# A change to a kernel

A Trainium2 kernel in raw Bass. Each change is traced through the code before it is run; then its result is given, and at the end why.

## The inputs

From the reference program:

~~~python
kernel_name = 'mk_vit_tower_cls_d1_tok_img4096_r4_869221'
~~~

The reference program's inputs, by name, type and shape:

~~~text
x: float32 [32, 128, 64, 2]
cls_tok: float32 [1, 1, 1024]
L0_tok_log_dt: float32 [128]
L0_tok_B: float32 [128, 64, 2]
L0_tok_inv_A_real: float32 [128, 64]
L0_tok_A_imag: float32 [128, 64]
L0_attn_Wq: float32 [1024, 1024]
L0_attn_Wk: float32 [256, 1024]
L0_attn_Wv: float32 [256, 1024]
L0_attn_Wo: float32 [1024, 1024]
L0_ffn_w: float32 [1024, 1024]
L0_ffn_b: float32 [1024]
~~~

## The kernel

This version passes the check below. Parts that the changes do not touch are left out, as marked.

~~~python
from contextlib import ExitStack
from dataclasses import dataclass
import math
from typing import Any
import numpy as np
import concourse.bass as bass
from concourse import mybir
F32 = mybir.dt.float32
F32R = mybir.dt.float32r
BF16 = mybir.dt.bfloat16
I32 = mybir.dt.int32
ALU = mybir.AluOpType
ACT = mybir.ActivationFunctionType
AX = mybir.AxisListType
P = 128
NB = 32
NH = 128
NS = 64
L = 1024
JB = 8
PB = L // JB
HEADS, HKV, DH = 32, 8, 32
GQ = HEADS // HKV
HALVES = HEADS // 16
EC = L // P
KV = HKV * DH
QKV = L + 2 * KV
NBLK = QKV // 512
# ... lines 29 to 34 left out
NCP = NH // CP
# ... lines 36 to 71 left out
def shifted(tile, k):
    m, p = tile
    q = p + k
    return m + q // 2, q % 2
def number(tile):
    return 2 * tile[0] + tile[1]
def nth(tile):
    return number(tile) + 1
def fixed(tile):
    return isinstance(tile[0], int)
def at(tile, n):
    return fixed(tile) and number(tile) == n
def exists(tile, count):
    return not fixed(tile) or 0 <= number(tile) < count
def has_rows(tile):
    return not fixed(tile) or -1 <= number(tile) < NB
def last_rows(tile):
    return at(tile, -1)
def at_least(eng, sem, value):
    if isinstance(value, int) and value <= 0:
        return
    eng.wait_ge(sem, value)
def columns(shape, dtype):
    return int(np.prod(shape)) * mybir.dt.size(dtype) // 4
ARENA = 52016
W_BLOCK = 2 * EC * BK
MIX = (
# ... lines 99 to 111 left out
MIX_LOOP = (("yb", 8192, (2, CP, PB), F32), ("ho", 44096, (2, CH, 2 * PB), F32), ("cls_sb", 48192, (L,), F32))
WEIGHTS = tuple((f"w_{part}{b}", W_BLOCK * b + EC * BK * i, (EC, BK), F32R)
                for b in range(NBLK) for i, part in enumerate(("hi", "lo")))
RAW = (("raw2", 31808, (4, L), F32), ("raw1", 35904, (4, L), F32), ("raw0", 40000, (4, L), F32))
W_PREP = (("w_raw", 36928, (4, L), F32), ("wq", 50496, (2, L), BF16))
ATTENTION = (
    ("xT_hi", 24576, (2, EC, P + 2), F32R), ("xT_lo", 26656, (2, EC, P + 2), F32R),
    ("hbuf", 28736, (2, L), F32), ("xn", 30784, (L,), F32), ("sm", 31808, (2, GQ, P), F32),
    ("qT", 32832, (HALVES, GQ, P), F32), ("kT", 33856, (2, HALVES, P), F32), ("v_sb", 34368, (2, KV), F32),
# ... lines 121 to 127 stand in the diff
    ("ya", 6144, (2, L), F32), ("wo_hi", 8192, (EC, L), F32R), ("wo_lo", 16384, (EC, L), F32R),
    ("cT_hi", 24576, (2, EC, P), F32R), ("cT_lo", 26624, (2, EC, P), F32R), ("ctx_in", 28736, (2, L), F32),
    ("h_in0", 30784, (L,), F32), ("bias_sb", 32832, (L,), F32),
# ... lines 131 to 135 left out
def overlaid(nc, ctx, *layouts):
    tensors = {}
    for i, layout in enumerate(layouts):
        with ExitStack() as placed:
            end = 0
            for name, first, shape, dtype in layout:
                assert first >= end and first % 8 == 0, name
                if first > end:
                    placed.enter_context(nc.sbuf_tensor(f"gap{i}_{end}", [P, first - end], F32))
# ... lines 145 to 147 left out
    ctx.enter_context(nc.sbuf_tensor("arena", [P, ARENA], F32))
    return tensors
def overlaid_banks(nc, ctx, *layouts):
# ... lines 151 to 155 left out
    ctx.enter_context(nc.psum_tensor("banks", [P, 8, BK], F32))
# ... lines 157 to 177 left out
def mix_stage(nc, ctx, x, log_dt, B, inv_A, A_im, consts, h_dram, sbuf, psum, cst, ident_b, half_c, less_magic,
# ... lines 179 to 181 left out
    def sem(name):
        return ctx.enter_context(nc.semaphore("mix_" + name))
    def block_of(slot):
        return 2 * (slot % (JB // 2)) + slot // (JB // 2)
    xin, yb, ho = sbuf["xin"], sbuf["yb"], sbuf["ho"]
# ... lines 187 to 194 left out
    ps = [psum[f"mix_ps{i}"] for i in range(OUT_BANKS)]
    g_ps = psum["mix_g"]
    ident = cst[:, C_ID:C_ID + P]
# ... lines 198 to 209 left out
    turned = sem("turned")
# ... lines 211 to 226 left out
    def sync(sp, load_cls, load_last_rows):
        sp.dma_start(o["x"][:, 0:NS], inv_A).then_inc(in_loaded, 16)
        sp.dma_start(o["x"][:, NS:NS + 1], log_dt.rearrange("(h a) -> h a", a=1)).then_inc(in_loaded, 16)
        sp.dma_start(aim[:], A_im).then_inc(in_loaded, 16)
        sp.dma_start(cst[:], consts[:, 0:C_KEEP]).then_inc(cst_loaded, 16)
        sp.dma_start(cst_mix[:], consts[:, C_KEEP:C_ALL]).then_inc(cst_loaded, 16)
        for r in range(XR):
            sp.dma_start(xin[:, 4 * r:4 * r + 4], x[4 * r:4 * r + 4].rearrange("c h n r -> h c n r")
                         ).then_inc(x_loaded[r], 16)
        sp.dma_start(bin_[:], B).then_inc(b_loaded, 16)
        load_next(sp)
        for k in range(NCP):
            for half in range(2):
                if (k, half) == (0, 1):
                    sp.wait_ge(products, 1)
                    load_cls(sp)
                sp.wait_ge(rows_out, unit(k, half, PAIRS))
                if (k, half) == (NCP - 1, 1):
                    load_last_rows(sp, ho[:, half, CH - 1, :], range(0, 2))
                for j in range(JB // 2):
                    h0 = k * CP + half * CH
                    sp.dma_start(h_dram[0:NB, h0:h0 + CH, 2 * j * PB:2 * (j + 1) * PB],
                                 ho[NB * j:NB * j + NB, half, :, :]).then_inc(rows_stored[half], 16)
# ... lines 250 to 278 left out
        for r, (kind, i) in enumerate(TURNS):
# ... lines 280 to 387 left out
    def vector(v):
# ... lines 389 to 393 left out
        V = nc.vector
# ... lines 395 to 498 left out
        for k in range(1, NCP):
            coefficients(k, 0)
            powers(k)
            if k + 1 < NCP:
# ... lines 503 to 511 stand in the diff
    TAIL = (-1, 1)
    def sem(name):
        return ctx.enter_context(nc.semaphore("att_" + name))
# ... lines 515 to 517 left out
    ident = cst[:, C_ID:C_ID + P]
    cls_sb, w_raw, wq, wq8 = sbuf["cls_sb"], sbuf["w_raw"], sbuf["wq"], sbuf["wq8"]
    xT_hi, xT_lo, hbuf, xn, sm = sbuf["xT_hi"], sbuf["xT_lo"], sbuf["hbuf"], sbuf["xn"], sbuf["sm"]
# ... lines 521 to 530 stand in the diff
    h_end_in = sem("h_end_in")
    v0_out = shared["v0_out"]
# ... lines 533 to 537 left out
    turned = sem("turned")
    hi_done = sem("hi_done")
    lo_done = sem("lo_done")
    ROUNDS = [("w", i) for i in range(EC)] + [("x", i) for i in range(XROUNDS)] + \
             [("w", i) for i in range(EC, NBLK * EC)]
    R_MIX, R_ALL = EC, len(ROUNDS)
# ... lines 544 to 549 left out
    quantised = sem("quantised")
    w_turned = sem("w_turned")
    w_stored = sem("w_stored")
    scales_out = shared["scales_out"]
# ... lines 554 to 556 left out
    rstd_ready = sem("rstd_ready")
    xn_ready = sem("xn_ready")
    x_turned = sem("x_turned")
    x_hi = sem("x_hi")
    x_lo = sem("x_lo")
    projected = sem("projected")
    v_stored = shared["v_stored"]
    rot_ready = sem("rot_ready")
    rope_ready = shared["rope_ready"]
# ... lines 566 to 568 left out
    q_stored = sem("q_stored")
    scored = sem("scored")
    masked = shared["masked"]
    negmax_ready = sem("negmax_ready")
    exp_done = sem("exp_done")
# ... lines 574 to 582 stand in the diff
    rest_out = shared["rest_out"]
    def group_at(t, s, lag):
        return (shifted(t, -1), s - lag) if s >= lag else (shifted(t, -2), s - lag + STEPS)
    def rounds_at(t, s):
        if at(t, -2):
            return {0: range(8, 12), 2: range(12, 14), 5: range(14, 16), 7: range(16, 18)}.get(s, ())
        if at(t, -1) and s < 4:
# ... lines 590 to 596 stand in the diff
        if at(t, -1):
            return {5: 0}.get(s)
# ... lines 599 to 612 left out
        return ()
    def wo_rounds_at(t, s):
# ... lines 615 to 621 stand in the diff
        body((0, 0))
        body((0, 1))
# ... lines 624 to 632 left out
    def load_cls(sp):
        sp.dma_start(cls_sb[:], cls.rearrange("a b e -> (a b) e").to_broadcast([P, L])).then_inc(cls_in, 16)
    def load_last_rows(eng, rows, parts):
        eng.wait_ge(rows_out, 8 * NCP)
# ... lines 637 to 648 stand in the diff
                         .rearrange("a t e -> (a t) e"), ctxo[:, half, :]).then_inc(ctx_stored[half], 16)
        def store_ml(b):
            sp.wait_ge(exp_done, STEPS * number(b) + STEPS)
            sp.dma_start(ml_dram[bass.ds(number(b), 1)], ml[P - 1:P, b[1]].rearrange("p s h -> p (s h)")
                         ).then_inc(ml_stored[b[1]], 16)
        def load_w_pair(i):
            if i < 2:
                sp.wait_ge(turned, R_RAW1)
# ... lines 657 to 665 stand in the diff
                sp.dma_start(h_dram[NB, NB:P], cls.rearrange("a b e -> (a b) e").to_broadcast([P - NB, L])
                             ).then_inc(rest_out, 16)
                sp.dma_start(h_dram[NB, 0:NB], h_dram[0:NB, P - 1, :]).then_inc(rest_out, 16)
# ... lines 669 to 690 stand in the diff
            sp.wait_ge(h_stored[half], 16 * JB // 2 * NCP)
        iterations(sp, body)
    def gpsimd(pool):
        G = nc.gpsimd
# ... lines 695 to 697 left out
        def rope_sum(t, blk):
            cols = KV if blk == 0 else BK
            rows = slice(0, NB if last_rows(t) else P)
# ... lines 701 to 703 left out
            elif blk == 0:
                at_least(pool, k_turned, number(t))
                dst = rsk[:]
            else:
# ... lines 708 to 713 stand in the diff
            G.tensor_tensor(pr[:, g % 4], pr[:, g % 4], ri[:, g % 2, :].unsqueeze(2).to_broadcast([P, GQ, P]),
                            ALU.mult).then_inc(p_ready, 1)
        def save_ctx(b, half):
            pool.wait_ge(ctx_ready, 2 * number(b) + half + 1)
            G.tensor_copy(c_end[:, GQ * half:GQ * half + GQ, bass.ds(number(b), 1)],
                          ctxo[:, half, :].rearrange("p (q k) -> p q k", q=GQ)[:, :, P - 1:P]
                          ).then_inc(ctx_saved, 1)
        def body(t):
# ... lines 722 to 729 stand in the diff
                if s == 1 and has_rows(b):
# ... lines 731 to 744 stand in the diff
    def pe_round(pe, r):
        kind, i = ROUNDS[r]
        if r == 0:
            pe.wait_ge(products, 2 * NCP)
# ... lines 749 to 757 left out
        bank = ps[r % 4 + (4 if r < R_MIX else 0)]
# ... lines 759 to 763 left out
    def tensor(pe, turn_wo, project_first):
        PARTS = ((xT_hi, w_hi), (xT_hi, w_lo), (xT_lo, w_hi))
        def project(t, n0, n1):
            for n in range(n0, n1):
# ... lines 768 to 785 left out
                mm = nc.tensor.matmul(bank[:], x_part[:, t[1], e, tok:tok + P], w_part[blk][:, e, :],
                                      start=(r == 0), stop=(r == EC * 3 - 1))
                if r == EC * 3 - 1:
                    mm.then_inc(projected, 1)
        def turn_k(t):
# ... lines 791 to 797 stand in the diff
            mm.then_inc(k_turned, 1)
# ... lines 799 to 805 stand in the diff
                    pe.wait_ge(x_lo, 2 * nth(b) + 4)
            else:
                pe.wait_ge(q_stored, 2 * u + 1)
            for q in range(GQ):
                mm = nc.tensor.transpose(Y_BANK[:, q * P:(q + 1) * P], rsq[:, q * P:(q + 1) * P], ident)
            mm.then_inc(q_turned, 1)
# ... lines 812 to 818 stand in the diff
                                         xn[:, (4 * r + q) * P:(4 * r + q + 1) * P], ident)
            mm.then_inc(x_turned, 1)
        def turn_w(u):
            pe.wait_ge(quantised, u + 1)
# ... lines 823 to 831 left out
            for i in range(EC):
                mm = nc.tensor.transpose(bank[:, i * P:(i + 1) * P], wq[:, u % 2, i * P:(i + 1) * P], ident_b[:])
            mm.then_inc(w_turned, 1)
        def scores(b, half):
            at_least(pe, masked, STEPS * number(b) + 4 * half)
            pe.wait_ge(q_stored, 2 * number(b) + half + 1)
            pe.wait_ge(k_stored, number(b) + 1)
            if at(b, 0) and half == 0:
                pe.wait_ge(w_stored, 6)
            for q in range(GQ):
                for j in range(4):
                    rows = slice(DH * j, DH * (j + 1))
# ... lines 844 to 900 stand in the diff
                    turn_w(u)
                if has_rows(t):
# ... lines 903 to 911 left out
    def act_round(act, r):
        kind, i = ROUNDS[r]
# ... lines 914 to 916 left out
        bank = ps[r % 4 + (4 if r < R_MIX else 0)]
        if kind == "x":
            nc.scalar.copy(xT_hi[:, :, 4 * i:4 * i + 4, 0],
                           bank[:].rearrange("p (c k) -> p c k", c=4)[:, :, 0].unsqueeze(1)
# ... lines 921 to 927 stand in the diff
                           ).then_inc(k_stored, 1)
        def store_q(t, half):
            act.wait_ge(q_turned, 2 * number(t) + half + 1)
            nc.scalar.copy(qT[:, half], Y_BANK[:].rearrange("p (q k) -> p q k", q=GQ)).then_inc(q_stored, 1)
# ... lines 932 to 939 left out
            a.then_inc(exp_done, 1)
        def split_x(n, r):
# ... lines 942 to 959 stand in the diff
            nc.scalar.activation(wq[:, u % 2, :], w_raw[:, u % 4, :], ACT.Identity, bias=less_magic[:]
                                 ).then_inc(quantised, 1)
# ... lines 962 to 965 left out
        def body(t):
            b, c, n = shifted(t, -1), shifted(t, -2), shifted(t, 1)
            for s in range(STEPS):
# ... lines 969 to 994 stand in the diff
                    store_w(u)
                for u in w_quantise_at(t, s):
# ... lines 997 to 1001 left out
    def vector(v, lower_wo, split_first):
        V = nc.vector
        def lower_round(r):
            kind, i = ROUNDS[r]
# ... lines 1006 to 1015 left out
        def statistics(n):
# ... lines 1017 to 1021 left out
            rows = slice(0, NB if last_rows(n) else P)
            for q in range(2):
                V.bn_stats(st[rows, q, :], hbuf[rows, n[1], q * BK:(q + 1) * BK]).then_inc(stats, 1)
            v.wait_ge(stats, 2 * u + 2)
            V.memset(gate[:], 0.0)
# ... lines 1027 to 1039 stand in the diff
            v.wait_ge(x_hi, 2 * nth(n) + r + 1)
            V.tensor_tensor(xT_lo[:, n[1], 4 * r:4 * r + 4, 1:WHOLE],
                            x_bank(n, r)[:].rearrange("p (c k) -> p c k", c=4),
                            xT_hi[:, n[1], 4 * r:4 * r + 4, 1:WHOLE].bitcast(F32), ALU.subtract
                            ).then_inc(x_lo, 1)
        def rotate(t, blk):
# ... lines 1046 to 1048 left out
            rows = slice(0, P)
            if last_rows(t):
                cos, sin = (C_EK, C_EK + DH) if blk == 0 else (C_EQ, C_EQ + DH)
                rows = slice(0, NB)
            count = rows.stop
            bank = PROJ[(t[1] + blk) % 2][rows, 0:heads * DH].rearrange("p (h d) -> p h d", d=DH)
# ... lines 1055 to 1061 left out
            V.tensor_tensor(b[:, :, 0:hd], bank[:, :, hd:DH],
                            cst[rows, sin:sin + hd].unsqueeze(1).to_broadcast([count, heads, hd]), ALU.mult)
# ... lines 1064 to 1078 stand in the diff
            at_least(v, exp_done, n - 1)
            V.tensor_tensor(sm[:, g % 2], S_BANK[g % 4][:].rearrange("p (q k) -> p q k", q=GQ),
# ... lines 1081 to 1107 left out
        def body(t):
            b, n = shifted(t, -1), shifted(t, 1)
            for s in range(STEPS):
# ... lines 1111 to 1116 stand in the diff
                if exists(d, NB):
                    mask(d, g)
# ... lines 1119 to 1122 left out
                    lower_round(r)
                if s == 1 and has_rows(n):
# ... lines 1125 to 1134 stand in the diff
                if i is not None:
                    round_w(i)
# ... lines 1137 to 1168 left out
def ffn_stage(nc, ctx, bias, h_dram, ctx_dram, tail_dram, v0_dram, scale_dram, ml_dram, out, sbuf, psum, cst, ident_b, half_c,
# ... lines 1170 to 1173 left out
    def sem(name):
        return ctx.enter_context(nc.semaphore("ffn_" + name))
    wo_raw, wo_hi, wo_lo, wq8 = sbuf["wo_raw"], sbuf["wo_hi"], sbuf["wo_lo"], sbuf["wq8"]
    w_scale, bias_sb, ctx_in = sbuf["w_scale"], sbuf["bias_sb"], sbuf["ctx_in"]
    h_in = [sbuf["h_in0"], sbuf["h_in1"]]
    cT_hi, cT_lo, h1, hb, xn, xr = sbuf["cT_hi"], sbuf["cT_lo"], sbuf["h1"], sbuf["hb"], sbuf["f_xn"], sbuf["xr"]
    ya, yo, xq, xqT = sbuf["ya"], sbuf["yo"], sbuf["xq"], sbuf["xqT"]
    prod, ctx_end, c_end = sbuf["prod"], sbuf["ctx_end"], sbuf["c_end"]
    q_end, k_end, v_end = sbuf["q_end"], sbuf["k_end"], sbuf["v_end"]
    ml_end, s_end, nm_end, e_end, w_end = sbuf["ml_end"], sbuf["s_end"], sbuf["nm_end"], sbuf["e_end"], sbuf["w_end"]
    st, mv, ve, rstd, gate, xm, xs, xi = small_sb
    ident = cst[:, C_ID:C_ID + P]
    C_BANK = [psum["ffn_c0"], psum["ffn_c1"]]
    Y_BANK = [psum["ffn_y0"], psum["ffn_y1"]]
    O_BANK = [psum["ffn_o0"], psum["ffn_o1"]]
# ... lines 1189 to 1195 left out
    h_loaded = [sem(f"h_loaded{i}") for i in range(2)]
# ... lines 1197 to 1205 left out
    rstd_ready = sem("rstd_ready")
# ... lines 1207 to 1219 left out
    c_end_turned = sem("c_end_turned")
    end_link = sem("end_link")
# ... lines 1222 to 1228 stand in the diff
    def last_rows(t):
        return at(t, NB)
# ... lines 1231 to 1244 left out
    def load_ctx(sp, n):
        if not fixed(n) or number(n) >= 2:
            sp.wait_ge(c_lo, 2 * number(n) - 2)
        if not last_rows(n):
            for half in range(2):
                sp.wait_ge(ctx_stored[half], 16 * (number(n) + 1))
        src = tail_dram if last_rows(n) else ctx_dram[bass.ds(number(n), 1)].rearrange("a t e -> (a t) e")
        sp.dma_start(ctx_in[:, n[1], :], src).then_inc(ctx_loaded[n[1]], 16)
    def load_h(sp, n):
        if not fixed(n) or number(n) >= 2:
            sp.wait_ge(resid, 2 * number(n) - 2)
        sp.dma_start(h_in[n[1]][:], h_dram[bass.ds(number(n), 1)].rearrange("a t e -> (a t) e")
                     ).then_inc(h_loaded[n[1]], 16)
# ... lines 1258 to 1266 stand in the diff
        sp.dma_start(w_scale[:], scale_dram.to_broadcast([P, L])).then_inc(scales_in, 16)
        sp.wait_ge(scored, 2 * NB)
        sp.dma_start(bias_sb[:], bias.rearrange("(a o) -> a o", a=1).to_broadcast([P, L])).then_inc(bias_in, 16)
    def sync(sp):
        def store(c):
            sp.wait_ge(out_ready, number(c) + 1)
            if last_rows(c):
                for p in range(2):
                    sp.wait_ge(out_stored[p], 16 * NB // 2)
                sp.dma_start(out[:, P, :], yo[0:NB, c[1], :]).then_inc(out_stored[c[1]], 16)
                sp.dma_start(out[:, 0, :], yo[NB:2 * NB, c[1], :]).then_inc(out_stored[c[1]], 16)
            else:
                sp.dma_start(out[bass.ds(number(c), 1), 1:P + 1, :].rearrange("a t e -> (a t) e"),
                             yo[:, c[1], :]).then_inc(out_stored[c[1]], 16)
        def body(t):
            if exists(shifted(t, 2), NT):
                load_ctx(sp, shifted(t, 2))
            if exists(shifted(t, 1), NT) and not at(t, 0):
                load_h(sp, shifted(t, 1))
            if exists(shifted(t, -2), NT):
                store(shifted(t, -2))
            if at(t, 2):
                sp.wait_ge(v0_out, 16)
                for q in range(GQ):
                    sp.dma_start(tail_dram[NB:P].rearrange("t (g q d) -> t g q d", g=HKV, q=GQ)[:, :, q, :],
                                 v0_dram.rearrange("o (g d) -> o g d", g=HKV).to_broadcast([P - NB, HKV, DH])
                                 ).then_inc(rest_out, 16)
            if at(t, 3):
# ... lines 1295 to 1300 stand in the diff
        iterations(sp, body)
        for p in range(2):
            sp.wait_ge(out_stored[p], 16 * ((NT + 1 - p) // 2 + (p == NB % 2)))
# ... lines 1304 to 1384 left out
    def tensor(pe):
# ... lines 1386 to 1412 left out
        def body(t):
# ... lines 1414 to 1425 left out
            if exists(c, NT):
                dense_layer(c, 0)
# ... lines 1428 to 1434 stand in the diff
        def body(t):
            c, n = shifted(t, -1), shifted(t, 1)
            if exists(n, NT) and not last_rows(n):
                upper_ctx(act, n)
            if exists(c, NT):
                act.wait_ge(xq_turned, number(c) + 1)
                nc.scalar.copy(xqT[:, c[1], :, :].rearrange("p c k -> p (c k)"), psb[:]).then_inc(xq_stored, 1)
            if last_rows(n):
                upper_ctx(act, n)
            if at(t, 1):
                act.wait_ge(end_args, 1)
                nc.scalar.activation(e_end[0:NB], w_end[0:NB], ACT.Exp).then_inc(end_exp, 1)
        iterations(act, body)
    def vector(v):
        V = nc.vector
# ... lines 1450 to 1561 left out
    return Engines(sync, gpsimd, tensor, scalar, vector), load_first, load_scales, turn_wo, project_first, copy_wo, lower_wo, \
        upper_first, lower_first
# ... lines 1564 to 1569 stand in the diff
    scale_dram = nc.dram_tensor("w_scales", (1, L), F32, kind="Internal").ap()
    with ExitStack() as ctx:
        sbuf = overlaid(nc, ctx, MIX, MIX_LOOP, WEIGHTS, RAW, W_PREP, ATTENTION, WO_RAW, FFN)
        psum = overlaid_banks(
# ... lines 1574 to 1578 left out
        def sb(name, shape, dt=F32):
            return ctx.enter_context(nc.sbuf_tensor(name, [P] + list(shape), dt))
        def sem(name):
            return ctx.enter_context(nc.semaphore(name))
        cst = sb("cst", (C_KEEP,))
        ident_b = sb("ident_b", (P,), BF16)
        half_c = sb("half_c", (1,))
        less_magic = sb("less_magic", (1,))
        att_small = (sb("ml", (2, 2, HEADS)), sb("ri", (2, GQ)), sb("st", (2, 6)), sb("mv", (2,)), sb("ve", (1,)),
                     sb("rstd", (1,)), sb("gate", (1,)), sb("wmax", (EC,)), sb("wsc", (EC,)), sb("winv", (EC,)))
        ffn_small = (sb("ffn_st", (2, 6)), sb("ffn_mv", (2,)), sb("ffn_ve", (1,)), sb("ffn_rstd", (1,)),
                     sb("ffn_gate", (1,)), sb("xm", (1,)), sb("xs", (2, 1)), sb("xi", (1,)))
        raw_in = [sem(f"raw_in{i}") for i in range(NBLK)]
        wo_in = [sem(f"wo_in{i}") for i in range(2)]
        h_stored = [sem(f"h_stored{i}") for i in range(2)]
# ... lines 1594 to 1602 stand in the diff
            sp.dma_start(raw0[:, 0:2, :], Wk.rearrange("(t p) e -> p t e", p=P)).then_inc(raw_in[0], 16)
            sp.dma_start(raw0[:, 2:4, :], Wv.rearrange("(t p) e -> p t e", p=P)).then_inc(raw_in[0], 16)
# ... lines 1605 to 1609 left out
        def load_wo(sp):
            for b in range(2):
                sp.dma_start(sbuf["wo_raw"][:, 4 * b:4 * b + 4, :],
                             Wo[b * BK:(b + 1) * BK, :].rearrange("(t p) f -> p t f", p=P)).then_inc(wo_in[b], 16)
        def load_w(sp, rows, i):
            return sp.dma_start(rows, w[2 * i * P:2 * (i + 1) * P, :].rearrange("(t p) i -> p t i", p=P))
# ... lines 1616 to 1623 stand in the diff
        with nc.Block() as block:
# ... lines 1625 to 1631 stand in the diff
                mix.gpsimd(pool)
                att.gpsimd(pool)
                ffn.gpsimd(pool)
            @block.tensor
            def _(pe):
                mix.tensor(pe, lambda i: turn_first(pe, i))
                att.tensor(pe, turn_wo, project_first)
                ffn.tensor(pe)
# ... lines 1640 to 1646 stand in the diff
                mix.vector(v)
                att.vector(v, lower_wo, lower_first)
# ... lines 1649 to 1665 left out
~~~

## The check

Each version is built for the chip and then run in the instruction-level simulator with its race detector on. The run must end, and the outputs must be finite and agree with the reference within bounds. A version can fail by a data race, a semaphore race, a deadlock, NaN or inf, wrong values, a read of memory that it has not written, or a refusal by the build. The simulator fills memory that was never written with NaN and refuses most reads of bytes that still belong to an earlier tile.

## Change 1, to the kernel above

~~~diff
--- before.py
+++ after.py
@@ -121,7 +121,8 @@
     ("pr", 34880, (4, GQ, P), F32), ("pT", 36928, (HALVES, 4, GQ * P), F32), ("ctxo", 41024, (HALVES, GQ * P), F32),
     ("ra", 42048, (BK,), F32), ("rb", 42560, (BK,), F32), ("rsq", 43072, (BK,), F32), ("rsk", 43584, (KV,), F32),
     ("c_end", 43840, (EC, P), F32), ("q_end", 44864, (L,), F32), ("k_end", 45888, (KV,), F32),
-    ("v_end", 46144, (KV,), F32), ("wq8", 46400, (EC, L), BF16))
+    ("v_end", 46144, (KV,), F32), ("wq8", 46400, (EC, L), BF16),
+    ("pB", 50496, (2, 4, GQ, DH), F32), ("v_new", 51520, (KV,), F32))
 WO_RAW = (("wo_raw", 0, (EC, L), F32),)
 FFN = (
     ("h1", 0, (2, L), F32), ("hb", 2048, (2, L), F32), ("f_xn", 4096, (L,), F32), ("xr", 5120, (L,), F32),
@@ -503,9 +504,8 @@
                 whole(k + 1)
             coefficients(k, 1)
     return Engines(sync, gpsimd, tensor, scalar, vector)
-def attention_stage(nc, ctx, cls, h_dram, ctx_dram, tail_dram, ml_dram, v0_dram, scale_dram, sbuf, psum, small_sb, cst,
-                    ident_b, half_c, less_magic, h_stored, products, rows_out, powers_ready, raw_in, load_wo,
-                    load_w, shared):
+def attention_stage(nc, ctx, cls, h_dram, p_dram, ctx_dram, tail_dram, ml_dram, v0_dram, scale_dram, sbuf, psum, small_sb, cst,
+                    ident_b, half_c, less_magic, h_stored, products, rows_out, powers_ready, raw_in, load_w, shared):
     XROUNDS = EC * P // BK
     STEPS = HKV
     WHOLE = P + 1
@@ -521,10 +521,11 @@
     qT, kT, v_sb, pr, pT, ctxo = sbuf["qT"], sbuf["kT"], sbuf["v_sb"], sbuf["pr"], sbuf["pT"], sbuf["ctxo"]
     ra, rb, rsq, rsk, c_end = sbuf["ra"], sbuf["rb"], sbuf["rsq"], sbuf["rsk"], sbuf["c_end"]
     q_end, k_end, v_end = sbuf["q_end"], sbuf["k_end"], sbuf["v_end"]
+    pB, v_new = sbuf["pB"], sbuf["v_new"]
     ml, ri, st, mv, ve, rstd, gate, wmax, wsc, winv = small_sb
     ps = [psum[f"att_ps{i}"] for i in range(8)]
     S_BANK = ps[0:4]
-    PT_BANK = ps[4]
+    C_BANK = ps[4]
     Y_BANK = ps[5]
     PROJ = [ps[6], ps[7]]
     h_loaded = [sem(f"h_loaded{i}") for i in range(2)]
@@ -574,9 +575,13 @@
     inverse_ready = sem("inverse_ready")
     p_ready = sem("p_ready")
     p_turned = shared["p_turned"]
-    p_stored = shared["p_stored"]
+    p_parted = shared["p_parted"]
+    p_whole = [sem(f"p_whole{i}") for i in range(HALVES)]
+    no_keys = sem("no_keys")
+    c_end_zero = sem("c_end_zero")
+    v_moved = sem("v_moved")
     weighed = shared["weighed"]
-    ctx_ready = sem("ctx_ready")
+    ctx_ready = shared["ctx_ready"]
     ctx_saved = shared["ctx_saved"]
     ctx_stored = shared["ctx_stored"]
     ml_stored = shared["ml_stored"]
@@ -590,7 +595,7 @@
             return range(18 + 2 * s, 20 + 2 * s)
         return ()
     def x_bank(n, r):
-        return PT_BANK if r == 1 and fixed(n) and nth(n) <= 2 else Y_BANK
+        return C_BANK if r == 1 and fixed(n) and nth(n) <= 2 else Y_BANK
     def heads_of(g):
         return slice(16 * (g // 4) + g % 4, 16 * (g // 4) + 16, 4)
     def w_round_at(t, s):
@@ -615,7 +620,7 @@
         n = STEPS if at(t, NB + 1) else 0
         return (2 * (s + n) - 2, 2 * (s + n) - 1) if at(t, NB) and s > 0 or at(t, NB + 1) and s == 0 else None
     def w_bank(u):
-        return S_BANK[u % 4] if u < 6 else PT_BANK
+        return S_BANK[u % 4] if u < 6 else C_BANK
     def iterations(eng, body):
         body((-1, 0))
         body((-1, 1))
@@ -637,12 +642,12 @@
         for j in parts:
             cols = L // GQ
             eng.dma_start(hbuf[0:NB, 1, j * cols:(j + 1) * cols], rows[NB * j:NB * j + NB]).then_inc(h_end_in, 16)
-    def sync(sp, load_first, load_scales):
-        def load(t):
-            if not at(t, 0):
-                sp.wait_ge(xn_ready, nth(t) - 1)
-            sp.dma_start(hbuf[:, t[1], :], h_dram[bass.ds(number(t), 1)].rearrange("a t e -> (a t) e")
-                         ).then_inc(h_loaded[t[1]], 16)
+    def load(eng, t):
+        if not at(t, 0):
+            eng.wait_ge(xn_ready, nth(t) - 1)
+        eng.dma_start(hbuf[:, t[1], :], h_dram[bass.ds(number(t), 1)].rearrange("a t e -> (a t) e")
+                      ).then_inc(h_loaded[t[1]], 16)
+    def sync(sp, load_scales):
         def store(b, half):
             sp.wait_ge(ctx_ready, 2 * number(b) + half + 1)
             sp.dma_start(ctx_dram[bass.ds(number(b), 1), :, half * BK:(half + 1) * BK]
@@ -657,9 +662,29 @@
             else:
                 sp.wait_ge(quantised, 2 * i - 2)
             load_w(sp, w_raw[:, 2 * (i % 2):2 * (i % 2) + 2, :], i).then_inc(w_in[i % 2], 16)
+        def no_later_keys():
+            sp.wait_ge(c_end_zero, 1)
+            for k, q in ((2, 0), (3, 0), (3, 1)):
+                sp.dma_start(p_dram[:, DH * k:DH * (k + 1), q, :].rearrange("g k f -> k g f"),
+                             c_end[DH * k:DH * (k + 1)]).then_inc(no_keys, 16)
+        def part_p(b, g):
+            sp.wait_ge(p_turned, STEPS * number(b) + g + 1)
+            for q in range(4):
+                keys = min(q + 2, 4)
+                sp.dma_start(p_dram[g].rearrange("(k d) q f -> q d k f", k=4)[q, :, 0:keys],
+                             pB[DH * q:DH * (q + 1), g % 2, 0:keys].rearrange("d k h f -> d k (h f)")
+                             ).then_inc(p_parted[g % 2], 16)
+        def whole_p(b, g):
+            if at(b, 0) and g == 0:
+                sp.wait_ge(quantised, EC)
+                sp.wait_ge(no_keys, 48)
+            sp.wait_ge(p_parted[g % 2], 256 * number(b) + 64 * (g // 2) + 64)
+            sp.dma_start(pT[:, g // 4, g % 4, :], p_dram[g].rearrange("k q f -> k (q f)")
+                         ).then_inc(p_whole[g // 4], 16)
         def body(t):
-            if exists(shifted(t, 2), NB):
-                load(shifted(t, 2))
+            c = shifted(t, -2)
+            if exists(shifted(t, 2), NB) and fixed(t) and number(t) <= 0:
+                load(sp, shifted(t, 2))
             if at(t, -2):
                 load_w_pair(0)
                 load_w_pair(1)
@@ -669,22 +694,27 @@
             if at(t, 0):
                 load_w_pair(2)
                 load_w_pair(3)
+                no_later_keys()
             if at(t, 1):
-                sp.wait_ge(v_stored, nth((0, 0)) + 1)
+                sp.wait_ge(v_moved, 1)
                 sp.dma_start(v0_dram, v_sb[0:1, 0, :]).then_inc(v0_out, 16)
             if at(t, 2):
                 sp.wait_ge(w_scaled, EC // 2)
                 with nc.allow_non_contiguous_dma(reason="1024 scales"):
                     sp.dma_start(scale_dram.rearrange("a (t p) -> (a p) t", p=P), wsc[:]).then_inc(scales_out, 16)
-            if at(t, NB - 1):
-                sp.wait_ge(projected, NBLK * nth(t) + 1)
-                load_wo(sp)
-            if at(t, NB):
-                load_first(sp)
-            if exists(shifted(t, -2), NB):
-                store_ml(shifted(t, -2))
-                store(shifted(t, -2), 0)
-                store(shifted(t, -2), 1)
+            for s in range(STEPS):
+                if s == 4 and exists(c, NB):
+                    store(c, 0)
+                d, g = group_at(t, s, 4)
+                if exists(d, NB):
+                    part_p(d, g)
+                d, g = group_at(t, s, 5)
+                if exists(d, NB):
+                    whole_p(d, g)
+                if s == 1 and exists(c, NB):
+                    store_ml(c)
+                if s == 7 and exists(c, NB):
+                    store(c, 1)
             if at(t, NB):
                 load_scales(sp)
         for half in range(2):
@@ -708,6 +738,11 @@
                 at_least(pool, q_turned, 2 * number(t) + blk - 1)
                 dst = rsq[:]
             G.tensor_tensor(dst, ra[rows, 0:cols], rb[rows, 0:cols], ALU.add).then_inc(rope_ready, 1)
+        def normalise(n):
+            G.tensor_scalar(xn[:], hbuf[:, n[1], :], mv[:, 0:1], rstd[:], ALU.subtract, ALU.mult
+                            ).then_inc(xn_ready, 1)
+        def move_v(t):
+            G.tensor_copy(v_sb[:, t[1], :], v_new[:]).then_inc(v_moved, 1)
         def normalise_p(b, g):
             n = STEPS * number(b) + g
             pool.wait_ge(inverse_ready, n + 1)
@@ -722,8 +757,16 @@
             b, c, n = shifted(t, -1), shifted(t, -2), shifted(t, 1)
             if at(t, -1):
                 pool.wait_ge(xn_ready, 1)
-                G.memset(c_end[:], 0.0)
+                G.memset(c_end[:], 0.0).then_inc(c_end_zero, 1)
             for s in range(STEPS):
+                if s == 2 and exists(b, NB):
+                    pool.wait_ge(v_stored, nth(b) + 1)
+                    if not fixed(b) or number(b) >= 2:
+                        pool.wait_ge(weighed, 2 * (number(b) - 1))
+                        pool.wait_ge(v0_out, 16)
+                if s == 3 and has_rows(n) and not last_rows(n):
+                    pool.wait_ge(rstd_ready, nth(n) + 1)
+                    pool.wait_ge(x_turned, 2 * nth(n))
                 d, g = group_at(t, s, 3)
                 if exists(d, NB):
                     normalise_p(d, g)
@@ -731,14 +774,18 @@
                     rope_sum(b, 2)
                 if s == 2 and has_rows(n):
                     inverse_deviation(n)
-                if s == 3 and exists(c, NB):
-                    save_ctx(c, 0)
+                if s == 2 and exists(b, NB):
+                    move_v(b)
+                if s == 3 and has_rows(n) and not last_rows(n):
+                    normalise(n)
                 if s == 4 and has_rows(t):
                     rope_sum(t, 0)
-                if s == 5 and exists(c, NB):
-                    save_ctx(c, 1)
+                if s == 4 and exists(c, NB):
+                    save_ctx(c, 0)
                 if s == 7 and has_rows(t):
                     rope_sum(t, 1)
+                if s == 7 and exists(c, NB):
+                    save_ctx(c, 1)
         pool.wait_ge(cls_var_ready, 1)
         G.tensor_tensor(rstd[:], ve[:], half_c[:], ALU.pow).then_inc(cls_rstd_ready, 1)
         iterations(pool, body)
@@ -791,7 +838,6 @@
             u = number(t)
             pe.wait_ge(rope_ready, NBLK * nth(t) + 1)
             at_least(pe, q_stored, 2 * u)
-            at_least(pe, ctx_ready, 2 * u - 2)
             pe.wait_ge(x_lo, 2 * nth(t) + 2)
             for a in range(HALVES):
                 mm = nc.tensor.transpose(Y_BANK[:, a * P:(a + 1) * P], rsk[:, a * P:(a + 1) * P], ident)
@@ -799,7 +845,6 @@
         def turn_q(b, half):
             u = number(b)
             pe.wait_ge(rope_ready, NBLK * nth(b) + 2 + half)
-            at_least(pe, ctx_ready, 2 * u - 2 + half)
             if half == 0:
                 pe.wait_ge(k_stored, u + 1)
                 if exists(shifted(b, 1), NB):
@@ -812,7 +857,6 @@
         def turn_x(n, r):
             pe.wait_ge(xn_ready, nth(n) + 1)
             at_least(pe, x_lo, 2 * nth(n) + (r if x_bank(n, r) is Y_BANK else 0))
-            at_least(pe, ctx_ready, 2 * number(n) - 4)
             at_least(pe, k_stored, number(n))
             for q in range(4):
                 mm = nc.tensor.transpose(x_bank(n, r)[:, q * P:(q + 1) * P],
@@ -844,57 +888,44 @@
                     mm = nc.tensor.matmul(S_BANK[j][:, q * P:(q + 1) * P], qT[rows, half, q, :],
                                           kT[rows, b[1], half, :], start=True, stop=True)
             mm.then_inc(scored, 1)
-        def turn_p(b, g):
-            n = STEPS * number(b) + g
-            pe.wait_ge(p_ready, n + 1)
-            at_least(pe, p_stored, n)
-            if at(b, 0) and g == 0:
-                pe.wait_ge(w_stored, EC)
-            for q in range(GQ):
-                mm = nc.tensor.transpose(PT_BANK[:, q * P:(q + 1) * P], pr[:, g % 4, q, :], ident)
-            mm.then_inc(p_turned, 1)
         def weigh(b, half):
             u = number(b)
-            pe.wait_ge(p_stored, STEPS * u + 4 * half + 4)
-            pe.wait_ge(v_stored, nth(b) + 1)
+            if at(b, 0) and half == 0:
+                pe.wait_ge(w_stored, EC)
+            pe.wait_ge(p_whole[half], 64 * (u + 1))
+            pe.wait_ge(v_moved, u + 1)
             at_least(pe, ctx_ready, 2 * u + half)
-            if exists(shifted(b, 1), NB):
-                pe.wait_ge(q_stored, 2 * u + 3 + half)
-            else:
-                pe.wait_ge(q_stored, 2 * u + 2)
             for j in range(4):
                 g = 4 * half + j
                 for q in range(GQ):
-                    mm = nc.tensor.matmul(Y_BANK[DH * q:DH * (q + 1), j * P:(j + 1) * P],
+                    mm = nc.tensor.matmul(C_BANK[DH * q:DH * (q + 1), j * P:(j + 1) * P],
                                           v_sb[:, b[1], g * DH:(g + 1) * DH],
-                                          pT[:, half, j, q * P:(q + 1) * P], start=True, stop=True)
+                                          pT[:, half, j, :].rearrange("p (a h f) -> p h a f", a=4, h=GQ)[:, q],
+                                          start=True, stop=True)
             mm.then_inc(weighed, 1)
         def body(t):
             b, c, n = shifted(t, -1), shifted(t, -2), shifted(t, 1)
             per_step = NBLK * EC * 3 // STEPS
             ahead = 4
             for s in range(STEPS):
+                if s % 4 == 1 and exists(b, NB):
+                    scores(b, s // 4)
+                if s == 5 and exists(t, NB):
+                    turn_k(t)
                 if has_rows(t):
                     project(t, s * per_step, s * per_step + ahead)
-                if s % 4 == 1 and exists(b, NB):
-                    scores(b, s // 4)
-                d, g = group_at(t, s, 4)
-                if exists(d, NB):
-                    turn_p(d, g)
                 if s == 0 and exists(b, NB):
                     turn_q(b, 0)
-                if s == 2 and exists(c, NB):
-                    weigh(c, 0)
                 if s == 3 and exists(b, NB):
                     turn_q(b, 1)
-                if s == 4 and exists(c, NB):
-                    weigh(c, 1)
-                if s == 5 and exists(t, NB):
-                    turn_k(t)
+                if s == 3 and exists(c, NB):
+                    weigh(c, 0)
                 if s == 6 and has_rows(n):
                     turn_x(n, 0)
                 if s == 7 and has_rows(n):
                     turn_x(n, 1)
+                if s == 7 and exists(c, NB):
+                    weigh(c, 1)
                 for r in rounds_at(t, s):
                     pe_round(pe, r)
                 for u in w_turns_at(t, s):
@@ -921,7 +952,7 @@
                            .to_broadcast([P, 2, 4])).then_inc(hi_done, 1)
         else:
             nc.scalar.copy(w_hi[i // EC][:, i % EC, :], bank[:]).then_inc(hi_done, 1)
-    def scalar(act, copy_wo, split_first):
+    def scalar(act, copy_wo, split_first, load_wo, load_first):
         def store_k(t):
             act.wait_ge(k_turned, number(t) + 1)
             nc.scalar.copy(kT[:, t[1]], Y_BANK[:, 0:HALVES * P].rearrange("p (a k) -> p a k", a=HALVES)
@@ -942,18 +973,20 @@
             act.wait_ge(x_turned, 2 * nth(n) + r + 1)
             nc.scalar.copy(xT_hi[:, n[1], 4 * r:4 * r + 4, 1:WHOLE],
                            x_bank(n, r)[:].rearrange("p (c k) -> p c k", c=4)).then_inc(x_hi, 1)
-        def store_p(b, g):
-            if at(b, 0) and g == 0:
-                act.wait_ge(quantised, EC)
-            act.wait_ge(p_turned, STEPS * number(b) + g + 1)
-            at_least(act, weighed, 2 * number(b) + g // 4 - 1)
-            nc.scalar.copy(pT[:, g // 4, g % 4, :], PT_BANK[:]).then_inc(p_stored, 1)
+        def store_v(t):
+            bank = PROJ[t[1]]
+            act.wait_ge(projected, NBLK * nth(t) + 1)
+            if last_rows(t):
+                nc.scalar.copy(v_end[0:NB], bank[0:NB, KV:2 * KV]).then_inc(v_stored, 1)
+                return
+            at_least(act, v_moved, number(t))
+            nc.scalar.copy(v_new[:], bank[:, KV:2 * KV]).then_inc(v_stored, 1)
         def context(b, half):
             u = 2 * number(b) + half
             act.wait_ge(weighed, u + 1)
             at_least(act, ctx_stored[half], 16 * number(b))
             at_least(act, ctx_saved, u - 1)
-            nc.scalar.copy(ctxo[:, half, :], Y_BANK[:]).then_inc(ctx_ready, 1)
+            nc.scalar.copy(ctxo[:, half, :], C_BANK[:]).then_inc(ctx_ready, 1)
         def quantise_w(u):
             act.wait_ge(w_rounded, u + 1)
             at_least(act, w_turned, u - 1)
@@ -969,26 +1002,34 @@
                 if wo_rounds_at(t, s):
                     copy_wo(act, wo_rounds_at(t, s)[0])
                     copy_wo(act, wo_rounds_at(t, s)[1])
-                d, g = group_at(t, s, 4)
-                if exists(d, NB):
-                    store_p(d, g)
+                if s == 0 and exists(shifted(t, 2), NB) and not (fixed(t) and number(t) <= 0):
+                    if at(t, 1):
+                        for half in range(2):
+                            act.wait_ge(h_stored[half], 16 * JB // 2 * NCP)
+                    load(act, shifted(t, 2))
                 if s == 0 and exists(b, NB):
                     store_q(b, 0)
                 if s == 0 and at(t, NB):
                     act.wait_ge(projected, NBLK * (NB + 1))
+                    load_first(act)
                     split_first(act)
-                if s == 2 and exists(c, NB):
-                    context(c, 0)
                 if s == 3 and exists(b, NB):
                     store_q(b, 1)
-                if s == 4 and exists(c, NB):
-                    context(c, 1)
+                if s == 3 and exists(c, NB):
+                    context(c, 0)
+                if s == 3 and at(t, NB - 1):
+                    act.wait_ge(projected, NBLK * nth(t) + 1)
+                    load_wo(act)
+                if s == 4 and has_rows(t):
+                    store_v(t)
                 if s == 5 and exists(t, NB):
                     store_k(t)
                 if s == 6 and has_rows(n):
                     split_x(n, 0)
                 if s == 7 and has_rows(n):
                     split_x(n, 1)
+                if s == 7 and exists(c, NB):
+                    context(c, 1)
                 for r in rounds_at(t, s):
                     act_round(act, r)
                 for u in w_turns_at(t, s):
@@ -1027,13 +1068,10 @@
             V.bn_aggr(mv[rows], st[rows].rearrange("p a b -> p (a b)")).then_inc(aggr, 1)
             v.wait_ge(aggr, u + 1)
             V.tensor_scalar(ve[rows], mv[rows, 1:2], 1e-5, None, ALU.add).then_inc(var_ready, 1)
-        def normalise(n):
-            u = nth(n)
-            v.wait_ge(rstd_ready, u + 1)
-            at_least(v, x_turned, 2 * u)
-            if last_rows(n):
-                v.wait_ge(turned, R_MIX + XROUNDS)
-            rows = slice(0, NB if last_rows(n) else P)
+        def normalise_last_rows(n):
+            v.wait_ge(rstd_ready, 1)
+            v.wait_ge(turned, R_MIX + XROUNDS)
+            rows = slice(0, NB)
             V.tensor_scalar(xn[rows], hbuf[rows, n[1], :], mv[rows, 0:1], rstd[rows], ALU.subtract, ALU.mult
                             ).then_inc(xn_ready, 1)
         def split_x(n, r):
@@ -1064,15 +1102,14 @@
             V.tensor_tensor(b[:, :, hd:DH], bank[:, :, 0:hd],
                             cst[rows, sin + hd:sin + DH].unsqueeze(1).to_broadcast([count, heads, hd]),
                             ALU.mult).then_inc(rot_ready, 1)
-        def store_v(t):
-            bank = PROJ[t[1]]
-            if last_rows(t):
-                V.tensor_copy(v_end[0:NB], bank[0:NB, KV:2 * KV]).then_inc(v_stored, 1)
-                return
-            if not fixed(t) or number(t) >= 2:
-                v.wait_ge(weighed, 2 * (number(t) - 1))
-                v.wait_ge(v0_out, 16)
-            V.tensor_copy(v_sb[:, t[1], :], bank[:, KV:2 * KV]).then_inc(v_stored, 1)
+        def part_turned(b, g):
+            n = STEPS * number(b) + g
+            v.wait_ge(p_ready, n + 1)
+            at_least(v, p_parted[g % 2], 256 * number(b) + 64 * (g // 2))
+            if at(b, 0) and g == 0:
+                v.wait_ge(w_turned, EC)
+            V.transpose(pB[:, g % 2].rearrange("p k h f -> p h k f"),
+                        pr[:, g % 4].rearrange("p h (k f) -> p h k f", k=4)).then_inc(p_turned, 1)
         def mask(b, g):
             n = STEPS * number(b) + g
             v.wait_ge(scored, 2 * number(b) + g // 4 + 1)
@@ -1111,6 +1148,9 @@
                 d, g = group_at(t, s, 3)
                 if exists(d, NB):
                     inverse(d, g)
+                d, g = group_at(t, s, 4)
+                if exists(d, NB):
+                    part_turned(d, g)
                 if s == 7 and has_rows(n):
                     split_x(n, 0)
                 d, g = group_at(t, s, 1)
@@ -1125,10 +1165,8 @@
                     statistics(n)
                 if s == 3 and has_rows(t):
                     rotate(t, 0)
-                if s == 4 and has_rows(t):
-                    store_v(t)
-                if s == 4 and has_rows(n):
-                    normalise(n)
+                if s == 4 and last_rows(n):
+                    normalise_last_rows(n)
                 if s == 6 and has_rows(t):
                     rotate(t, 1)
                 i = w_round_at(t, s)
@@ -1222,7 +1260,8 @@
     end_args = sem("end_args")
     end_exp = sem("end_exp")
     end_ready = sem("end_ready")
-    weighed, masked, p_stored, p_turned = shared["weighed"], shared["masked"], shared["p_stored"], shared["p_turned"]
+    weighed, masked, p_parted, p_turned = shared["weighed"], shared["masked"], shared["p_parted"], shared["p_turned"]
+    ctx_ready = shared["ctx_ready"]
     ctx_stored, ctx_saved, ml_stored = shared["ctx_stored"], shared["ctx_saved"], shared["ml_stored"]
     rest_out, scales_out, v_stored = shared["rest_out"], shared["scales_out"], shared["v_stored"]
     v0_out = shared["v0_out"]
@@ -1258,9 +1297,9 @@
     def load_first(sp):
         sp.wait_ge(xn_ready, NB + 1)
         sp.wait_ge(x_turned, 2 * NB + 2)
-        for t in ((0, 0), (0, 1)):
-            load_ctx(sp, t)
-            load_h(sp, t)
+        load_ctx(sp, (0, 0))
+        load_h(sp, (0, 0))
+        load_ctx(sp, (0, 1))
     def load_scales(sp):
         sp.wait_ge(rope_ready, NBLK * (NB + 1))
         sp.wait_ge(scales_out, 16)
@@ -1295,6 +1334,9 @@
                 sp.wait_ge(end_ready, 1)
                 sp.dma_start(tail_dram[0:NB], ctx_end[0:NB]).then_inc(rest_out, 16)
                 sp.wait_ge(rest_out, 16 * (3 + GQ))
+        for i in range(2):
+            sp.wait_ge(p_parted[i], 256 * NB)
+        load_h(sp, (0, 1))
         for i in range(2):
             sp.wait_ge(ml_stored[i], 16 * NB // 2)
         sp.dma_start(ml_end[0:NB].rearrange("p s h -> p (s h)"), ml_dram).then_inc(ml_in, 16)
@@ -1428,7 +1470,7 @@
                 dense_layer(c, 1)
             if at(t, 2):
                 turn_c_end()
-        pe.wait_ge(p_stored, 8 * NB)
+        pe.wait_ge(ctx_ready, 2 * NB)
         pe.wait_ge(masked, 8 * NB)
         iterations(pe, body)
     def scalar(act):
@@ -1564,6 +1606,7 @@
 def program(nc, x, cls_tok, log_dt, B, inv_A, A_im, Wq, Wk, Wv, Wo, w, bias, consts, out):
     h_dram = nc.dram_tensor("h_rows", (NB + 1, P, L), F32, kind="Internal").ap()
     ctx_dram = nc.dram_tensor("ctx_turned", (NB, P, L), F32, kind="Internal").ap()
+    p_dram = nc.dram_tensor("p_blocks", (HKV, P, 4, P), F32, kind="Internal").ap()
     tail_dram = nc.dram_tensor("ctx_last_rows", (P, L), F32, kind="Internal").ap()
     ml_dram = nc.dram_tensor("softmax_last_rows", (NB, 2 * HEADS), F32, kind="Internal").ap()
     v0_dram = nc.dram_tensor("cls_value", (1, KV), F32, kind="Internal").ap()
@@ -1594,9 +1637,10 @@
         products = sem("mix_products")
         rows_out = sem("mix_rows_out")
         powers_ready = sem("mix_powers_ready")
-        shared = {name: sem(name) for name in ("v_stored", "rope_ready", "masked", "p_turned", "p_stored", "weighed",
-                                               "ctx_saved", "rest_out", "scales_out", "v0_out")}
+        shared = {name: sem(name) for name in ("v_stored", "rope_ready", "masked", "p_turned", "weighed",
+                                               "ctx_ready", "ctx_saved", "rest_out", "scales_out", "v0_out")}
         shared["ctx_stored"] = [sem(f"ctx_stored{i}") for i in range(2)]
+        shared["p_parted"] = [sem(f"p_parted{i}") for i in range(2)]
         shared["ml_stored"] = [sem(f"ml_stored{i}") for i in range(2)]
         def load_qkv(sp):
             raw0 = sbuf["raw0"]
@@ -1616,8 +1660,8 @@
         mix = mix_stage(nc, ctx, x, log_dt, B, inv_A, A_im, consts, h_dram, sbuf, psum, cst, ident_b, half_c, less_magic,
                         h_stored, products, rows_out, powers_ready, load_qkv)
         att, turn_first, copy_first, load_cls, load_last_rows, x_turned, scored, rope_ready, xn_ready = attention_stage(
-            nc, ctx, cls_tok, h_dram, ctx_dram, tail_dram, ml_dram, v0_dram, scale_dram, sbuf, psum, att_small, cst,
-            ident_b, half_c, less_magic, h_stored, products, rows_out, powers_ready, raw_in, load_wo, load_w, shared)
+            nc, ctx, cls_tok, h_dram, p_dram, ctx_dram, tail_dram, ml_dram, v0_dram, scale_dram, sbuf, psum, att_small, cst,
+            ident_b, half_c, less_magic, h_stored, products, rows_out, powers_ready, raw_in, load_w, shared)
         ffn, load_first, load_scales, turn_wo, project_first, copy_wo, lower_wo, upper_first, lower_first = ffn_stage(
             nc, ctx, bias, h_dram, ctx_dram, tail_dram, v0_dram, scale_dram, ml_dram, out, sbuf, psum, cst, ident_b, half_c,
             ffn_small, wo_in, shared, x_turned, scored, rope_ready, xn_ready)
@@ -1625,7 +1669,7 @@
             @block.sync
             def _(sp):
                 mix.sync(sp, load_cls, load_last_rows)
-                att.sync(sp, load_first, load_scales)
+                att.sync(sp, load_scales)
                 ffn.sync(sp)
             @block.gpsimd
             def _(pool):
@@ -1640,7 +1684,7 @@
             @block.scalar
             def _(act):
                 mix.scalar(act, lambda i: copy_first(act, i), load_last_rows)
-                att.scalar(act, copy_wo, upper_first)
+                att.scalar(act, copy_wo, upper_first, load_wo, load_first)
                 ffn.scalar(act)
             @block.vector
             def _(v):
~~~

### Trace

1. Hunks in order.
 - The layout adds `pB` at 50496 and `v_new` at 51520.
 - `attention_stage` gains `p_dram` and loses `load_wo`; `PT_BANK` becomes `C_BANK` (bank 4).
 - Semaphores: `p_stored` goes; `p_parted[2]`, `p_whole[2]`, `no_keys`, `c_end_zero`, `v_moved` come; `ctx_ready` is shared.
 - Sync gains `no_later_keys`, `part_p`, `whole_p`; later `load`, `load_wo` and `load_first` move to ScalarE.
 - GpSimd gains `normalise`, `move_v` and later `save_ctx` steps.
 - PE drops `turn_p`, sends `weigh` to `C_BANK`, and drops `ctx_ready` waits in three turns.
 - ScalarE drops `store_p`, gains `store_v`, moves `context`.
 - VectorE gains `part_turned`, and loses `store_v` and most of `normalise`.
 - FFN loads `h_in1` later and waits on `ctx_ready`.

2. Space. `pB` is 2·4·4·32 = 1024 columns, 50496 to 51520. `v_new` is 256, ending at 51776, below ARENA = 52016. `pB` covers exactly `wq` (2·1024 bf16 = 1024 columns). `part_turned(0,0)` has `v.wait_ge(w_turned, EC)`, so all eight `wq` reads are over. `pT` covers `w_raw` (36928 to 41024); `whole_p(0,0)` waits `quantised, EC`. MIX entries near 51520 are left out.

3. Is the block transpose right? `V.transpose` turns 32×32 blocks on VectorE, SBUF to SBUF, as the Trainium skill's Vector page describes. `pB` partition 32q+d then holds key d of block k and 32 queries f for each head h. `part_p` writes row (k d), query block q, columns (h f). `whole_p` puts 512 columns per key, and `weigh` picks head q through `"p (a h f) -> p h a f"`, giving 4·32 = 128 queries. The index algebra agrees.

4. Are all `p_dram` blocks written? q=0 writes keys 0,1; q=1 writes 0..2; q=2,3 write 0..3. Missing are (2,0), (3,0), (3,1), exactly the three zero DMAs of `no_later_keys`, 48 in `no_keys`. Their source `c_end` is zeroed with `c_end_zero`. `save_ctx(0,0)` overwrites it only after `ctx_ready`, hence `weighed`, hence `p_whole`, hence the `no_keys` wait on sync. That the dropped probabilities are zero rests on mask constants left out.

5. `pB` and `p_parted`. Four DMAs add 64; four groups of one parity add 256 per tile. `part_turned(0,2)` wants 64, group 0's total; `part_turned(1,0)` wants 256; `part_turned(31,7)` wants 7936+192 = 8128, group 5's total. `whole_p(31,7)` wants 8192. A later same-parity `part_p` needs the preceding one complete through `p_turned`, so increments of two groups never mix in a wait.

6. Can `p_dram` or `pT` be overwritten early? `part_p` has no `p_whole` wait. At t=3, `part_p(2,0)` is at s=4, after `store(c=1,0)`, which waits `ctx_ready` 3. That follows `weigh(1,0)`, which waited `p_whole[0]` 128. The `pT` half 0 write `whole_p(2,0)` comes at s=5, after the same wait. For half 1, `store(1,1)` at t=3 s=7 precedes `part_p(2,4)` at t=4 s=0 and `whole_p(2,4)` at s=1. Both close by sync's program order of waits.

7. Liveness. At t, `weigh(c,0)` at s=3 needs groups 0..3; the last is `whole_p(c,3)` at sync s=0. `weigh(c,1)` at s=7 needs group 7, issued at s=4. Sync's s=4 store needs ScalarE's s=3 `context`, which needs PE s=3. VectorE's s=7 `part_turned(b,3)` needs `part_p(b,1)` at sync s=5. No cycle appears. At the end, c=31 is at t=33 = NB+1 and its groups run through s=4.

8. V path. `store_v(0)` makes `v_stored` 2; `move_v(0)` at t=1 wants nth+1 = 2. `store_v(1)` wants `v_moved` 1, issued at GpSimd s=2. `move_v(2)` at t=3 waits `weighed` 2 and `v0_out`, so slot 0 is free. `weigh(31)` wants `v_moved` 32. GpSimd reads SBUF `v_new`, never PSUM.

9. `normalise` on GpSimd. It waits `rstd_ready` nth+1 and `x_turned` 2·nth, covering the scalar and `xn`. Could VectorE rewrite `mv` first? `statistics(n+1)` runs at s=1 of the next body, after `split_x(n,0)` at s=7, which waits `x_hi`, fed by `turn_x(n)`, fed by `xn_ready`. Closed. The two incrementers of `xn_ready` are ordered by `pool.wait_ge(xn_ready, 1)`.

10. Banks. `C_BANK` also holds `turn_x` r=1 for n ≤ 1 and `turn_w` 6,7. `turn_k(1)` waited `x_lo` 6, and `weigh(0,0)` waits `w_stored` EC. Reuse waits `ctx_ready`. `Y_BANK` no longer holds context, so the removed waits are not needed; `turn_q`, `turn_k`, `turn_x` keep `x_lo`, `q_stored`, `k_stored`.

11. Does `store_v` meet `rotate(t,0)`? ScalarE reads `PROJ[t[1]]` columns 256:512 while VectorE reads 0:256 of the same bank after the same projection. At t=-1 or 0 no printed wait orders them. Both are reads, so values and a write-based race are not at stake; yet the Trainium skill's PSUM page counts read against read as a chip collision. Whether the detector flags it does not show. This stays open.

12. Moved loads. ScalarE's `load(3)` at t=1 waits both `h_stored` and `xn_ready` 3. `load_wo` keeps `projected` 3·32+1. `load_first` keeps `xn_ready` 33 and `x_turned` 66, covering `hbuf` and `xn` under `ctx_in` and `h_in0`. `load_h((0,1))` waits `p_parted` 8192 each, so `pB` is drained wherever `h_in1` lies over it (its offset is left out).

13. `v_end` (46144) lies over `ho`, and ScalarE now writes it. It follows `projected` 1 and so `xn_ready` 1, the same event that lets GpSimd clear `c_end` over `ho`'s other part. The deciding waits for this half are left out.

14. Weighing. The riskiest new accesses are the `p_dram` and `pT` rewrites without a direct wait; `store(c, half)` on sync closes them. What remains is the read-read bank sharing of step 11 and the hidden waits of step 13. No printed line makes a failure certain, so a pass is forecast, with a race next.

Verdict before the run: it passes the check (chance of passing: 66 in 100).

### Result

The version failed with a data race.

~~~text
RaceCondition: Single-core race (core 0)
WRITE(v_end) without proper synchronization with prior op READ(ho) that updates h_stored1 to 464, but this WRITE only waited on h_stored1 >= 448. The prior op is SDMA packets on HWDGE queue of SP (qSPDynamicHW) engines 0,1,2,3,4,5,6,7,8,9,10,11,12,13,14,15 (#87 on engine 0).
Prior Instruction I-157 :  SP DMACopy out=[dt.float32@h_rows_set+122880:[[131072, 32], [1024, 8], [1, 256]]] in=[dt.float32@ho_set+2048:[[4096, 32], [256, 8], [1, 256]]] queue=qSPDynamicHW mode=Copy oob_is_err=True cce_op=AluOpType.bypass single_packet=False ant_dge_precooked=True  update:S[h_stored1]+=16
Current Instruction I-5553 : ACT TensorCopy wait:S[att_projected]>=1 out=[dt.float32@v_end_set:[[256, 32], [1, 256]]] in=[dt.float32@att_ps7_set+256:[[512, 32], [1, 256]]]  update:S[v_stored]++1
~~~

## Trying a fix

The current instruction is ScalarE's copy into `v_end` in `store_v((-1, 1))`; the prior one is sync's store from `ho` half 1, which starts at 44096 + 2048 = 46144, exactly `v_end`. With `CH` = 8 and `NCP` = 8, the rows at 122880 / 1024 = 120 make it k = 7, j = 0, raising `h_stored[1]` to 29·16 = 464. ScalarE is known to have waited only for 448, k = 6. The change moved `store_v` off VectorE, whose ordering likely came from a left-out wait; `projected` 1 does not carry it. All four k = 7 stores must land, so `store_v` needs `h_stored[1]` at 16·4·8 = 512. Waiting there leaves other tiles alone. `v_end` misses half 0, and the moved `load` already waits for both halves.

~~~diff
--- before.py
+++ after.py
@@ -978,4 +978,5 @@
             act.wait_ge(projected, NBLK * nth(t) + 1)
             if last_rows(t):
+                act.wait_ge(h_stored[1], 16 * JB // 2 * NCP)
                 nc.scalar.copy(v_end[0:NB], bank[0:NB, KV:2 * KV]).then_inc(v_stored, 1)
                 return
~~~

The count 512 is the complete total of `h_stored[1]`, so every `ho` half 1 store has finished reading before `v_end` is written. Sync issues those stores before its attention work, so no cycle is expected. No space changes. What remains is a second fault behind this one: `v_new` or `pB` over a left-out MIX entry, the shared bank reads of step 11, or the late `h_in1` load. A pass is more likely than not. Chance of passing: 70 in 100.

The patched version failed with a data race.

~~~text
PsumBankConflict: PSUM bank conflict (core 0): DVE READ(att_ps7) and the earlier Activation READ(att_ps7) both use PSUM bank 7, partitions 0-31, and nothing orders them: the earlier instruction is Activation instruction #258 and engine DVE is only synchronized with Activation instructions through #257. Two engines may not access one 2048-byte PSUM bank within the same 32-partition quadrant at the same time, reads included and whether or not their bytes overlap (here partitions 0-31 on Activation and 0-31 on DVE): the bank is one single-ported RAM per partition and the hardware does not arbitrate. On trn2 the NEFF runs to completion and NRT reports TRAINIUM_NC_ERROR_TYPE_PSUM_COLLISION (NRT_EXEC_COMPLETED_WITH_ERR, code 1004), a colliding read can return corrupted data and a colliding Activation or DVE write is mostly dropped; measured for every pairing of a PE write, an Activation read or write and a DVE read or write in one block, clean across quadrants and across banks. Order the two with a semaphore wait, or put them on different banks. (neuron-cc's scheduler fences such pairs, in
~~~

### A second try, on top of the first

The first fault is gone: `v_end` is no longer reported, and a second fault that it hid now shows, the one that step 11 left open. `att_ps7` is `PROJ[1]`. The earlier Activation read, instruction #258, is likely `store_v((-1, 1))`, whose 32 rows are the partitions 0-31; the DVE read is likely `rotate((-1, 1), 0)`, since `(1 + 0) % 2` picks the same bank. Both start from `projected` alone. Before the change VectorE ran both in program order, at s = 3 and 4. `store_v` must again follow `rotate(t, 0)`, for every t and both banks, so ScalarE waits for `rot_ready` at `NBLK * nth(t) + 1`. The reverse order would hold VectorE's s = 3 for ScalarE's s = 4 and risk a cycle.

~~~diff
--- before.py
+++ after.py
@@ -975,4 +975,5 @@
                            x_bank(n, r)[:].rearrange("p (c k) -> p c k", c=4)).then_inc(x_hi, 1)
         def store_v(t):
+            act.wait_ge(rot_ready, NBLK * nth(t) + 1)
             bank = PROJ[t[1]]
             act.wait_ge(projected, NBLK * nth(t) + 1)
~~~

`rotate` adds one to `rot_ready` per block, in the order 0, 1, 2, so the count is 1 for the last rows and rises by 3 per tile. `store_k` at s = 5 already depends on the same rotation through `rope_ready` and `k_turned`, so no cycle is expected. Block 2 in that bank rests on a left-out wait of `project`, likely for `v_stored`. Another hidden fault, in `v_new`, `pB` or `h_in1`, is the main risk. Chance of passing: 68 in 100.

The patched version passed the check.

The passing run confirms both waits together; no run tested the second alone, and the patched version was not run on a chip. It cures both faults. ScalarE's V copy no longer overlaps `rotate(t, 0)`. "`store_v` must again follow" is too strong: either order avoids the collision. "Both start from `projected` alone" guesses at left-out lines for `rotate` and is false for `store_v`: on the last rows it also waits for `h_stored[1]`, and from tile 1 on for `v_moved`, though neither orders it against `rotate(t, 0)`. In the first try, "All four k = 7 stores must land" needs a reason: only the j = 0 store reads partitions 0-31, which `v_end[0:NB]` overwrites, but the four share one semaphore, so a count below 512 can be filled by the others' increments. The half 1 wait under `at(t, 1)` is now redundant.

## Why change 1 failed

A DMA still reads its source until it completes, and the Trainium skill's DMA page makes only the full semaphore count proof of completion. Before the change VectorE made this write; what ordered it there is not printed, likely a wait on that queue. A late read would put V data into `h_dram`; whether the projection's delay always hides this on a chip is not run.

The second rule is the Trainium skill's PSUM page's: two engines may not access one bank and 32-partition quadrant at once, reads included, even at disjoint columns. VectorE's own queue kept both reads apart before the change.

The trace in hindsight. Step 13 reached the place, "`v_end` (46144) lies over `ho`, and ScalarE now writes it", then rested on `projected` 1 and `xn_ready` 1. Neither counts store completions. It also likened the write to the `c_end` clear, which lies over half 0 (43840 to 44864) and runs on another engine. Step 12 cited ScalarE's `h_stored` waits for `load(3)` at t = 1 without asking what ScalarE had already overwritten. `iterations` begins with negative tiles and `store_v` runs under `has_rows(t)`, so the tile -1 write precedes them; that order was printed.

Step 11 named the second fault and left it open because it was unsure of the detector. Its claim that, both being reads, values "are not at stake" is false: the message says that a colliding read can return corrupted data. The second run settles that: reads alone are reported. The patched version orders the pair with `rot_ready`, reached when that rotation's last read is done. Step 14's pass rested on these two open points.

To carry over. When a write over overlaid SBUF moves to another engine, list every earlier access to those bytes, DMA reads included, and find what orders it before the write: for a DMA, for example, a wait for its full count on the new engine ahead of the write, or on another engine whose later semaphore the new engine waits for. A wait placed after the write does not cover it. When a PSUM read moves, order it against every other engine's accesses to the same bank and 32-partition quadrant, reads included.
